# Graph convolution, message passing and gated update over sixteen graphs

A Trainium2 kernel in raw Bass, and a series of changes to it. Each change is traced through the code, then its result is given.

The kernel handles sixteen graphs as eight pairs: a prologue prepares the weights and the first pair, and `pair_loop` then runs each pair while it starts the next. The sync engine issues the DMAs; the tensor engine does the matmuls and transposes into eight PSUM banks; the scalar, vector and pool engines do the normalisations, splits and gates. `split3` forms a product from high and low halves, so each entry of `weight_halves` is converted by `weights_hi` on the scalar engine and completed by `weights_lo` on the vector engine. All order between engines comes from counting semaphores: `after(pair, s)` gives the count for slot `s` of a pair, and `w_hi` and `w_lo` count weight entries in index order. PSUM banks are shared between stages, for example banks 4 and 5 for the x1 transposes and the messages.

## The inputs

The reference program's inputs, by name, type and shape:

~~~text
x: float32 [16, 512, 128]
adj: float32 [16, 512, 512]
L0_gnn_W: float32 [128, 128]
L0_gnn_b: float32 [128]
L1_gnn_w_se: float32 [3, 128]
L1_gnn_b_se: float32 [3]
L1_gnn_conv1_w: float32 [128, 128, 1]
L1_gnn_bn1_g: float32 [128]
L1_gnn_bn1_b: float32 [128]
L1_gnn_bn1_m: float32 [128]
L1_gnn_bn1_v: float32 [128]
L1_gnn_conv2_w: float32 [128, 128, 17]
L1_gnn_bn2_g: float32 [128]
L1_gnn_bn2_b: float32 [128]
L1_gnn_bn2_m: float32 [128]
L1_gnn_bn2_v: float32 [128]
L1_gnn_w_msg: float32 [128, 128]
L1_gnn_b_msg: float32 [128]
L1_gnn_w_ih: float32 [384, 256]
L1_gnn_b_ih: float32 [384]
L1_gnn_w_hh: float32 [384, 128]
L1_gnn_b_hh: float32 [384]
~~~

## The kernel

This version passes the check below. Parts that the changes do not touch are left out, as marked.

~~~python
from contextlib import ExitStack
import concourse.bass as bass
from concourse import mybir
FP32 = mybir.dt.float32
FP32R = mybir.dt.float32r
ACT = mybir.ActivationFunctionType
ALU = mybir.AluOpType
G, N, D, TAPS, SE = 16, 512, 128, 17, 3
P = 128
NB = N // P
PAIRS = G // 2
HALO = TAPS // 2
TAP_GROUPS = -(-TAPS // 3)
PRODUCTS = (TAP_GROUPS,) * 3 + (TAPS // 3,)
PADDED = N + 2 * HALO + 2
WIN = N + 2 * HALO
EPS = 1e-5
COLUMNS = {"wmsgT": D, "wseT": SE, "coef": 8, "bih": 3, "bhh": 3, "bn": 8}
DIST_ROWS = 8 * SE
def distance_factors():
    import numpy as np
    hi, lo, minus = (1, 0, 0), (-1, 1, 0), (0, 0, -1)
# ... lines 23 to 29 left out
def after(pair, slot):
    return pair * 2 + (slot + 1)
def loaded(pair):
    return (pair + 1) * 16
def of_pair(pair, step, steps):
    return pair * steps + (step + 1)
def gnn_kernel(nc, t, out):
    ctx = ExitStack()
    with ctx:
        def sb(name, shape, dt=FP32):
            return ctx.enter_context(nc.sbuf_tensor(name, shape, dt))
        def sem(name):
            return ctx.enter_context(nc.semaphore(name))
# ... lines 43 to 63 left out
        def two(name, shape, dt=FP32):
            return [sb(f"{name}{s}", shape, dt) for s in range(2)]
# ... lines 66 to 111 left out
        ps = ctx.enter_context(nc.psum_tensor("ps", [P, 8, N], FP32))
        X1_BANK, MSG_BANK, Y1_BANK, ADJ_BANK, Y_BANK = (4, 5), (4, 5), (6, 3), (4, 5), (4, 5)
        CONV1_BANK, EMBED_BANK, GATHER_BANK = 6, 7, (6, 7)
        GATE_R, GATE_Z, GATE_HN, GATE_IN = range(4)
        def bank(i):
            return ps[:, i, :]
        first_in, columns_in, staged_in, taps_in = sem("first_in"), sem("columns_in"), sem("staged_in"), sem("taps_in")
        b0_in, bmsg_in, bse_in = sem("b0_in"), sem("bmsg_in"), sem("bse_in")
        wse_ok, taps_step, w_hi, w_lo = sem("wse_ok"), sem("taps_step"), sem("w_hi"), sem("w_lo")
        fold_ok, fold_step = sem("fold_ok"), sem("fold_step")
        half_ok, fold_var, fold_pow = sem("half_ok"), sem("fold_var"), sem("fold_pow")
        halo_ok, bse_zero, tap_zero = sem("halo_ok"), sem("bse_zero"), sem("tap_zero")
        adjN_in = sem("adjN_in")
        adjT_in = [sem(f"adjT_in{s}") for s in range(2)]
        xT_in = [sem(f"xT_in{s}") for s in range(2)]
        xN_in = [sem(f"xN_in{s}") for s in range(2)]
        out_stored = [sem(f"out_stored{s}") for s in range(2)]
        deg_ok, deg1_ok, dinv_ok, y_mm, yd_ok, l0_mm, z1_ok, z2_ok, z3_ok, y0_ok = (sem(x) for x in (
            "deg_ok deg1_ok dinv_ok y_mm yd_ok l0_mm z1_ok z2_ok z3_ok y0_ok").split())
        mv_ok, var_ok, rstd_ok, shift_ok, x1N_ok = (sem(x) for x in "mv_ok var_ok rstd_ok shift_ok x1N_ok".split())
        x1_mm, x1T_ok, x1h_ok, x1l_ok, c1_mm, h_ok, s_mm, sqr_ok, slin_ok, msg_mm, mb_ok, msg_ok = (sem(x) for x in (
            "x1_mm x1T_ok x1h_ok x1l_ok c1_mm h_ok s_mm sqr_ok slin_ok msg_mm mb_ok msg_ok").split())
# ... lines 134 to 149 left out
        def pair_loop(eng, body):
            body(0, 0, first=True)
            with eng.Fori(1, PAIRS - 2, 2) as pair:
                body(pair, 1)
                body(pair + 1, 0)
            body(PAIRS - 1, 1, last=True)
        @block.sync
        def _(sync):
            def load_features(pair, s, reuse):
                g = bass.ds(pair * 2 + s, 1)
                if reuse:
                    sync.wait_ge(y_mm, after(pair - 1, s))
                sync.dma_start(xT[s][:], t["xT"][g].rearrange("a p n -> p (a n)")).then_inc(xT_in[s], 16)
            def load_nodes(pair, s, reuse):
                g = bass.ds(pair * 2 + s, 1)
                if reuse:
                    sync.wait_ge(y0_ok, after(pair - 1, s))
                sync.dma_start(xN[s][:], t["xN"][g].rearrange("a (b p) n -> p (a b) n", p=P)).then_inc(xN_in[s], 16)
            def load_degrees(pair, s, reuse):
                if reuse:
                    sync.wait_ge(deg_ok, pair * 2 + s)
                sync.dma_start(adjN[:], t["adjN"][bass.ds(pair * 2 + s, 1)].rearrange("a (b p) n -> p (a b) n", p=P)).then_inc(adjN_in, 16)
            def load_edges(pair, s, reuse):
                if reuse:
                    sync.wait_ge(em_ok, after(pair - 1, s))
                sync.dma_start(adjT[s][:], t["adjT"][bass.ds(pair * 2 + s, 1)].rearrange("a (b p) n -> p (a b) n", p=P)).then_inc(adjT_in[s], 16)
            def store(pair, s):
                sync.wait_ge(out_ok, after(pair, s))
                sync.dma_start(out[bass.ds(pair * 2 + s, 1)].rearrange("a (b p) d -> p (a b) d", p=P), outN[s][:]).then_inc(out_stored[s], 16)
            def body(pair, par, first=False, last=False):
                if not last:
                    load_degrees(pair + 1, 0, True)
                    for s in range(2):
                        load_features(pair + 1, s, True)
                        load_nodes(pair + 1, s, True)
                    load_degrees(pair + 1, 1, True)
                if not first:
                    store(pair - 1, 0)
                    store(pair - 1, 1)
                if not last:
                    load_edges(pair + 1, 0, True)
                    load_edges(pair + 1, 1, True)
            sync.dma_start(first_weights[:], t["first_weights"]).then_inc(first_in, 16)
            load_degrees(0, 0, False)
            load_features(0, 0, False)
            load_edges(0, 0, False)
            load_features(0, 1, False)
            load_degrees(0, 1, True)
            sync.dma_start(columns[:], t["columns"]).then_inc(columns_in, 16)
            sync.dma_start(b0_rep[:], t["b0"].partition_broadcast(P)).then_inc(b0_in, 16)
            load_nodes(0, 0, False)
            load_edges(0, 1, False)
            sync.dma_start(staged, t["staged"]).then_inc(staged_in, 16)
            sync.wait_ge(bse_zero, 1)
            sync.dma_start(bse_col[0:DIST_ROWS, :], t["bse"]).then_inc(bse_in, 16)
            load_nodes(0, 1, False)
            sync.dma_start(w2[:, 0:TAPS, :], t["w2T"]).then_inc(taps_in, 16)
            sync.dma_start(bmsg_rep[:], t["bmsg"].partition_broadcast(P)).then_inc(bmsg_in, 16)
            pair_loop(sync, body)
            for s in range(2):
                store(PAIRS - 1, s)
            for s in range(2):
                sync.wait_ge(out_stored[s], 16 * PAIRS)
        @block.tensor
        def _(pe):
            def split3(o, wh, wl, parts, start, stop):
                nc.tensor.matmul(o, wh, parts[0], start=start, stop=False)
                nc.tensor.matmul(o, wh, parts[1], start=False, stop=False)
                return nc.tensor.matmul(o, wl, parts[0], start=False, stop=stop)
            def first_layer_in(pair, s):
                pe.wait_ge(xT_in[s], loaded(pair))
                for b in range(NB):
                    mm = nc.tensor.matmul(bank(Y_BANK[s])[:, b * D:(b + 1) * D], xT[s][:, b * P:(b + 1) * P], w0T,
                                          start=True, stop=True)
                mm.then_inc(y_mm, 1)
            def first_layer_adj(pair, s):
                pe.wait_ge(adjT_in[s], loaded(pair))
                pe.wait_ge(yd_ok, after(pair, s))
                for nb in range(NB):
                    for mb in range(NB):
                        mm = nc.tensor.matmul(bank(ADJ_BANK[s])[:, nb * D:(nb + 1) * D], adjT[s][:, mb, nb * P:(nb + 1) * P],
                                              yd[s][:, mb, :], start=mb == 0, stop=mb == NB - 1)
                mm.then_inc(l0_mm, 1)
            def transpose_x1(pair, s):
                pe.wait_ge(x1N_ok, after(pair, s))
                for b in range(NB):
                    mm = nc.tensor.transpose(bank(X1_BANK[s])[:, b * P:(b + 1) * P], x1N[s][:, b, :], ident)
                mm.then_inc(x1_mm, 1)
            def x1_products(pair, par, s, first):
                xs = (x1h[par][s], x1l[par][s])
                pe.wait_ge(x1h_ok, after(pair, s))
                pe.wait_ge(x1l_ok, after(pair, s))
                if s == 0 and not first:
                    pe.wait_ge(nml_ok, after(pair - 1, 1))
                    pe.wait_ge(nmh_ok, after(pair - 1, 1))
                if s == 1:
                    pe.wait_ge(h_ok, after(pair, 0))
                split3(bank(CONV1_BANK), w1h[:], w1l[:], xs, True, True).then_inc(c1_mm, 1)
                if s == 1:
                    pe.wait_ge(sqr_ok, after(pair, 0))
                    pe.wait_ge(slin_ok, after(pair, 0))
                split3(bank(EMBED_BANK), wseh[:], wsel[:], xs, True, True).then_inc(s_mm, 1)
                pe.wait_ge(x1T_ok, after(pair, s))
                for b in range(NB):
                    mm = nc.tensor.matmul(bank(MSG_BANK[s])[:, b * D:(b + 1) * D], x1T[par][s][:, b * P:(b + 1) * P], wmsgT,
                                          start=True, stop=True)
                mm.then_inc(msg_mm, 1)
            def conv2(pair, product, first):
                hi, lo, hi_ok, lo_ok, offset = (
                    (diff2h, diff2l, diff2h_ok, diff2l_ok, 0), (sum1h, sum1l, sum1h_ok, sum1l_ok, 1),
                    (diff1h, diff1l, diff1h_ok, diff1l_ok, 1), (diff2h, diff2l, diff2h_ok, diff2l_ok, 1))[product]
                pe.wait_ge(hi_ok, after(pair, 1))
                pe.wait_ge(lo_ok, after(pair, 1))
                if first:
                    pe.wait_ge(w_hi, X1_WEIGHTS + product + 1)
                    pe.wait_ge(w_lo, X1_WEIGHTS + product + 1)
                else:
                    pe.wait_ge((tr_ok, tz_ok, q1_ok, out_ok)[product], after(pair - 1, 1))
# ... lines 268 to 297 left out
            def cols(g):
                return slice(g * D, (g + 1) * D)
            def gate(pair, par, s, g):
                if g == GATE_R:
                    pe.wait_ge(xch_ok, after(pair, s))
                    pe.wait_ge(xcl_ok, after(pair, s))
                    pe.wait_ge(nmh_ok, after(pair, s))
                    pe.wait_ge(nml_ok, after(pair, s))
                if s == 1:
                    pe.wait_ge((tr_ok, tz_ok)[g], after(pair, 0))
                split3(bank(g), whhh[:, cols(g)], whhl[:, cols(g)], (x1h[par][s], x1l[par][s]), True, False)
                split3(bank(g), wihh[:, 0, cols(g)], wihl[:, 0, cols(g)], (xch[s][:], xcl[s][:]), False, False)
                split3(bank(g), wihh[:, 1, cols(g)], wihl[:, 1, cols(g)], (nmh[s][:], nml[s][:]), False, True).then_inc((r_mm, z_mm)[g], 1)
            def gates_n(pair, par, s):
                if s == 1:
                    pe.wait_ge(q1_ok, after(pair, 0))
                split3(bank(GATE_HN), whhh[:, cols(2)], whhl[:, cols(2)], (x1h[par][s], x1l[par][s]), True, True).then_inc(hn_mm, 1)
                if s == 1:
                    pe.wait_ge(q2_ok, after(pair, 0))
                split3(bank(GATE_IN), wihh[:, 0, cols(2)], wihl[:, 0, cols(2)], (xch[s][:], xcl[s][:]), True, False)
                split3(bank(GATE_IN), wihh[:, 1, cols(2)], wihl[:, 1, cols(2)], (nmh[s][:], nml[s][:]), False, True).then_inc(in_mm, 1)
            def transpose_y1(pair, s):
                pe.wait_ge(y1_ok, after(pair, s))
                for b in range(NB):
                    mm = nc.tensor.transpose(bank(Y1_BANK[s])[:, b * P:(b + 1) * P], y1[s][:, b * P:(b + 1) * P], ident)
                mm.then_inc(y1_mm, 1)
            def body(pair, par, first=False, last=False):
# ... lines 325 to 342 left out
                if first:
                    pe.wait_ge(w_hi, GATE_WEIGHTS)
                    pe.wait_ge(w_lo, GATE_WEIGHTS)
                gate(pair, par, 0, GATE_R)
                gate(pair, par, 0, GATE_Z)
                if not last:
                    transpose_x1(pair + 1, 0)
                gates_n(pair, par, 0)
                if not last:
                    x1_products(pair + 1, 1 - par, 0, False)
                    transpose_x1(pair + 1, 1)
                gate(pair, par, 1, GATE_R)
                if not last:
                    x1_products(pair + 1, 1 - par, 1, False)
                gate(pair, par, 1, GATE_Z)
                gates_n(pair, par, 1)
                if not last:
                    pe.wait_ge(h_ok, after(pair + 1, 1))
                else:
                    pe.wait_ge(nml_ok, after(pair, 1))
                transpose_y1(pair, 0)
            pe.wait_ge(first_in, 16)
            for s in range(2):
                first_layer_in(0, s)
                first_layer_adj(0, s)
            transpose_x1(0, 0)
            pe.wait_ge(w_hi, X1_WEIGHTS)
            pe.wait_ge(w_lo, X1_WEIGHTS)
            pe.wait_ge(columns_in, 16)
            x1_products(0, 0, 0, True)
            transpose_x1(0, 1)
            x1_products(0, 0, 1, True)
            pair_loop(pe, body)
            transpose_y1(PAIRS - 1, 1)
        @block.scalar
        def _(act):
            def scaled_blocks(out_, src, rs, sh):
                for b in range(NB):
                    i = nc.scalar.activation(out_[:, b, :], src[:, b, :], ACT.Identity, bias=sh[:, b:b + 1], scale=rs[:, b:b + 1])
                return i
            def degree(pair, s):
                act.wait_ge(adjN_in, (pair * 2 + (s + 1)) * 16)
                for b in range(NB):
                    i = nc.scalar.activation(adjN[:, b, :], adjN[:, b, :], ACT.Copy, accum_out=deg[s][:, b:b + 1])
                i.then_inc(deg_ok, 1)
            def weights_hi(start, stop):
                for dst, src, factor in weight_halves[start:stop]:
                    nc.scalar.activation(dst[0], src, ACT.Copy, scale=factor).then_inc(w_hi, 1)
            def x1_norm(pair, s):
                act.wait_ge(shift_ok, after(pair, s))
                scaled_blocks(x1N[s], y0[s], rstd[s], shift[s]).then_inc(x1N_ok, 1)
            def x1_out(pair, par, s, reuse):
                act.wait_ge(x1_mm, after(pair, s))
                if reuse:
                    act.wait_ge(y1_ok, after(pair - 2, s))
                nc.scalar.activation(x1T[par][s], bank(X1_BANK[s]), ACT.Copy).then_inc(x1T_ok, 1)
                nc.scalar.activation(x1h[par][s], bank(X1_BANK[s]), ACT.Copy).then_inc(x1h_ok, 1)
            def conv1_out(pair, s, first):
                act.wait_ge(c1_mm, after(pair, s))
                if not first:
                    act.wait_ge(sum1_ok, after(pair - 1, s))
                    act.wait_ge(diff1_ok, after(pair - 1, s))
                    act.wait_ge(diff2_ok, after(pair - 1, s))
                nc.scalar.activation(hT[s][:, HALO:HALO + N], bank(CONV1_BANK), ACT.Relu, bias=bn_fac[:, 1:2],
                                     scale=bn_fac[:, 0:1]).then_inc(h_ok, 1)
            def window_hi(pair, s, src, dst, src_ok, dst_ok, first):
                act.wait_ge(src_ok, after(pair, s))
                if not first:
                    act.wait_ge(c2_mm, of_pair(pair - 1, 3, 4))
                nc.scalar.activation(dst[:, s].rearrange("p e i -> p i e"), src.rearrange("p (i e) -> p i e", e=2),
                                     ACT.Copy).then_inc(dst_ok, 1)
            def embed_out(pair, s, first):
                act.wait_ge(s_mm, after(pair, s))
                if not first:
                    act.wait_ge(dL_ok, after(pair - 1, s))
                nc.scalar.activation(sqr[s][:], bank(EMBED_BANK), ACT.Square, bias=bse_col[:, 0:1]).then_inc(sqr_ok, 1)
                nc.scalar.activation(slin[s][:], bank(EMBED_BANK), ACT.Identity, bias=bse_lin[:, 0:1], scale=coef[:, 1:2]).then_inc(slin_ok, 1)
            def message_out(pair, s):
                act.wait_ge(mb_ok, after(pair, s))
                nc.scalar.activation(msg[s][:], mb_[s][:], ACT.Relu).then_inc(msg_ok, 1)
# ... lines 423 to 435 left out
            def conv2_out(pair, s, first):
                act.wait_ge(gc_step, of_pair(pair, 5, 6))
                if not first:
                    act.wait_ge(in_mm, after(pair - 1, s))
                nc.scalar.activation(xch[s][:], gc[s], ACT.Relu, bias=bn_fac[:, 3:4]).then_inc(xch_ok, 1)
                nc.scalar.activation(xcT[s], gc[s], ACT.Relu, bias=bn_fac[:, 3:4]).then_inc(xc_ok, 1)
            def gather_out(pair, s):
                act.wait_ge(nm_mm, after(pair, s))
                nc.scalar.activation(nmh[s][:], bank(GATHER_BANK[s]), ACT.Copy).then_inc(nmh_ok, 1)
            def gate_r_out(pair, s, first):
                act.wait_ge(r_mm, after(pair, s))
                if not first:
                    act.wait_ge(y1_ok, after(pair - 1, s))
                nc.scalar.activation(tr[s], bank(GATE_R), ACT.Tanh, bias=gbias[:, 0:1], scale=0.5).then_inc(tr_ok, 1)
            def gate_z_out(pair, s):
                act.wait_ge(z_mm, after(pair, s))
                nc.scalar.activation(tz[s], bank(GATE_Z), ACT.Tanh, bias=gbias[:, 1:2], scale=0.5).then_inc(tz_ok, 1)
            def new_state(pair, s):
                act.wait_ge(q2_ok, after(pair, s))
                nc.scalar.activation(nT[s], q2[s], ACT.Tanh, bias=bih[:, 2:3]).then_inc(n_ok, 1)
# ... lines 456 to 488 left out
                    window_hi(pair + 1, 1, diff2[1][:], diff2h, diff2_ok, diff2h_ok, False)
                    message_out(pair + 1, 0)
                gate_z_out(pair, 1)
                if not last:
                    window_hi(pair + 1, 0, sum1[0][:], sum1h, sum1_ok, sum1h_ok, False)
                    window_hi(pair + 1, 0, diff1[0][:], diff1h, diff1_ok, diff1h_ok, False)
                    window_hi(pair + 1, 1, sum1[1][:], sum1h, sum1_ok, sum1h_ok, False)
                    window_hi(pair + 1, 1, diff1[1][:], diff1h, diff1_ok, diff1h_ok, False)
                new_state(pair, 1)
            degree(0, 0)
            degree(0, 1)
            act.wait_ge(staged_in, 16)
            act.wait_ge(wse_ok, 1)
            weights_hi(0, X1_WEIGHTS)
            x1_norm(0, 0)
            act.wait_ge(taps_in, 16)
            act.wait_ge(tap_zero, 1)
            weights_hi(X1_WEIGHTS, X1_WEIGHTS + 1)
            x1_out(0, 0, 0, False)
            act.wait_ge(fold_ok, 1)
            act.wait_ge(halo_ok, 2)
            act.wait_ge(bse_in, 16)
            conv1_out(0, 0, True)
            x1_norm(0, 1)
            x1_out(0, 0, 1, False)
            embed_out(0, 0, True)
            window_hi(0, 0, diff2[0][:], diff2h, diff2_ok, diff2h_ok, True)
            conv1_out(0, 1, True)
            embed_out(0, 1, True)
            window_hi(0, 1, diff2[1][:], diff2h, diff2_ok, diff2h_ok, True)
            message_out(0, 0)
            act.wait_ge(taps_step, 3)
            weights_hi(X1_WEIGHTS + 1, X1_WEIGHTS + 3)
            for s in range(2):
                window_hi(0, s, sum1[s][:], sum1h, sum1_ok, sum1h_ok, True)
                window_hi(0, s, diff1[s][:], diff1h, diff1_ok, diff1h_ok, True)
            weights_hi(X1_WEIGHTS + 3, GATE_WEIGHTS)
            pair_loop(act, body)
            for s in range(2):
                out_norm(PAIRS - 1, s, True)
        @block.vector
        def _(dve):
            def blocks(x):
                return x.rearrange("p (b d) -> p b d", b=NB)
            def norm(pair, s, src, m, st, rs, sh, mv_ok, var_ok, rstd_ok, shift_ok):
# ... lines 534 to 539 left out
                dve.wait_ge(mv_ok, after(pair, s))
                nc.vector.tensor_scalar(rs[s][:], m[s][:, :, 1], EPS, None, ALU.add).then_inc(var_ok, 1)
            def norm_shift(pair, s, m, rs, sh, rstd_ok, shift_ok):
                dve.wait_ge(rstd_ok, after(pair, s))
                nc.vector.scalar_tensor_tensor(sh[s][:], m[s][:, :, 0], -1.0, rs[s][:], ALU.mult, ALU.mult).then_inc(shift_ok, 1)
            def degree(pair, s):
                dve.wait_ge(deg_ok, after(pair, s))
                nc.vector.tensor_scalar(deg[s][:], deg[s][:], 1.0, None, ALU.add).then_inc(deg1_ok, 1)
            def scale_in(pair, s, reuse):
                dve.wait_ge(dinv_ok, after(pair, s))
                dve.wait_ge(y_mm, after(pair, s))
                if reuse:
                    dve.wait_ge(out_stored[s], loaded(pair - 2))
                nc.vector.tensor_tensor(yd[s][:], blocks(bank(Y_BANK[s])), dinv[s][:].unsqueeze(2).to_broadcast([P, NB, D]),
                                        ALU.mult).then_inc(yd_ok, 1)
            def first_layer_out(pair, s):
                dve.wait_ge(l0_mm, after(pair, s))
                nc.vector.tensor_tensor(z1[s][:], blocks(bank(ADJ_BANK[s])), yd[s][:], ALU.add).then_inc(z1_ok, 1)
            def first_layer_sum(pair, s):
                dve.wait_ge(z3_ok, after(pair, s))
                dve.wait_ge(xN_in[s], loaded(pair))
                nc.vector.scalar_tensor_tensor(y0[s][:].rearrange("p b d -> p (b d)"), z3[s][:].rearrange("p b d -> p (b d)"), 0.0,
                                               xN[s][:].rearrange("p b d -> p (b d)"), ALU.max, ALU.add).then_inc(y0_ok, 1)
            def first_layer_norm(pair, s):
                dve.wait_ge(y0_ok, after(pair, s))
                norm(pair, s, y0[s], mv, stats, rstd, shift, mv_ok, var_ok, rstd_ok, shift_ok)
            def x1_lo(pair, par, s):
                dve.wait_ge(x1h_ok, after(pair, s))
                dve.wait_ge(x1T_ok, after(pair, s))
                nc.vector.tensor_tensor(x1l[par][s], x1T[par][s], x1h[par][s].bitcast(FP32), ALU.subtract).then_inc(x1l_ok, 1)
            def window_diff2(pair, s):
                dve.wait_ge(h_ok, after(pair, s))
                nc.vector.tensor_tensor(diff2[s][:], hT[s][:, 0:WIN], hT[s][:, 2:WIN + 2], ALU.subtract).then_inc(diff2_ok, 1)
            def window_lo(pair, s, src, hi, lo, hi_ok, lo_ok):
                dve.wait_ge(hi_ok, after(pair, s))
                nc.vector.tensor_tensor(lo[:, s].rearrange("p e i -> p i e"), src.rearrange("p (i e) -> p i e", e=2),
                                        hi[:, s].bitcast(FP32).rearrange("p e i -> p i e"), ALU.subtract).then_inc(lo_ok, 1)
            def dist_rows(pair, s):
                dve.wait_ge(sqr_ok, after(pair, s))
                dve.wait_ge(slin_ok, after(pair, s))
                nc.vector.scalar_tensor_tensor(su[s][:], sqr[s][:], coef[:, 0:1], slin[s][:], ALU.mult, ALU.add).then_inc(su_ok, 1)
                dve.wait_ge(su_ok, after(pair, s))
                nc.vector.tensor_copy(suh[:], su[s][:]).then_inc(suh_ok, 1)
                nc.vector.tensor_scalar(suR[s][:], su[s][:], coef[:, 3:4], coef[:, 4:5], ALU.mult, ALU.add).then_inc(suR_ok, 1)
                nc.vector.tensor_scalar(suL[s][:], su[s][:], coef[:, 6:7], coef[:, 7:8], ALU.mult, ALU.add).then_inc(suL_ok, 1)
            def dist_operands(pair, s):
                dve.wait_ge(suh_ok, after(pair, s))
                dve.wait_ge(suR_ok, after(pair, s))
                nc.vector.scalar_tensor_tensor(dR[s][:], suh[:].bitcast(FP32), coef[:, 2:3], suR[s][:], ALU.mult, ALU.add).then_inc(dR_ok, 1)
                dve.wait_ge(suL_ok, after(pair, s))
                nc.vector.scalar_tensor_tensor(dL[s][:], suh[:].bitcast(FP32), coef[:, 5:6], suL[s][:], ALU.mult, ALU.add).then_inc(dL_ok, 1)
            def message_out(pair, s, first):
                dve.wait_ge(msg_mm, after(pair, s))
                if not first:
                    dve.wait_ge(nm_mm, after(pair - 1, s))
                nc.vector.tensor_tensor(mb_[s][:], blocks(bank(MSG_BANK[s])), bmsg_rep[:].unsqueeze(1).to_broadcast([P, NB, D]),
                                        ALU.add).then_inc(mb_ok, 1)
            def mask(pair, s):
                dve.wait_ge(exp_ok, after(pair, s))
                nc.vector.tensor_tensor(em[s], em[s], adjT[s][:], ALU.mult).then_inc(em_ok, 1)
            def half(v, odd):
                return v.rearrange("p s (t e) -> p s t e", e=2)[:, :, :, odd]
            def combine(pair, par, step, first):
                product, odd, factor, before = ((1, 0, bn_fac[:, 2:3], None), (1, 1, bn_fac[:, 2:3], None), (2, 0, bn_fac[:, 2:3], 0),
                                                (2, 1, bn_minus[:], 1), (0, 0, bn_fac[:, 2:3], 2), (3, 1, bn_fac[:, 2:3], 3))[step]
                dve.wait_ge(c2_mm, of_pair(pair, product, 4))
                if before is not None:
                    dve.wait_ge(gc_step, of_pair(pair, before, 6))
                elif step == 0 and not first:
                    dve.wait_ge(xcl_ok, after(pair - 1, 1))
                added = x1T_pair[par][:] if before is None else gc_pair[:]
                nc.vector.scalar_tensor_tensor(half(gc_pair[:], odd), bank(product).rearrange("p (s t) -> p s t", s=2), factor,
                                               half(added, odd), ALU.mult, ALU.add).then_inc(gc_step, 1)
            def xc_lo(pair, s):
                dve.wait_ge(xc_ok, after(pair, s))
                dve.wait_ge(xch_ok, after(pair, s))
                nc.vector.tensor_tensor(xcl[s][:], xcT[s], xch[s][:].bitcast(FP32), ALU.subtract).then_inc(xcl_ok, 1)
            def nm_lo(pair, s):
                dve.wait_ge(nmh_ok, after(pair, s))
                nc.vector.tensor_tensor(nml[s][:], bank(GATHER_BANK[s]), nmh[s][:].bitcast(FP32), ALU.subtract).then_inc(nml_ok, 1)
            def gate_r_out(pair, s):
                dve.wait_ge(tr_ok, after(pair, s))
                nc.vector.tensor_scalar(tr1[s], tr[s], 1.0, 0.5, ALU.add, ALU.mult).then_inc(tr1_ok, 1)
            def new_state_in(pair, s):
                dve.wait_ge(tr1_ok, after(pair, s))
                dve.wait_ge(hn_mm, after(pair, s))
                nc.vector.scalar_tensor_tensor(q1[s], bank(GATE_HN), bhh[:, 2:3], tr1[s], ALU.add, ALU.mult).then_inc(q1_ok, 1)
                dve.wait_ge(q1_ok, after(pair, s))
                dve.wait_ge(in_mm, after(pair, s))
                nc.vector.tensor_tensor(q2[s], bank(GATE_IN), q1[s], ALU.add).then_inc(q2_ok, 1)
            def state_out(pair, s):
                dve.wait_ge(e1_ok, after(pair, s))
                nc.vector.scalar_tensor_tensor(e2[s], tz[s], 1.0, e1[s], ALU.add, ALU.mult).then_inc(e2_ok, 1)
                dve.wait_ge(e2_ok, after(pair, s))
                dve.wait_ge(e3_ok, after(pair, s))
                nc.vector.scalar_tensor_tensor(y1[s], e2[s], 0.5, e3[s], ALU.mult, ALU.add).then_inc(y1_ok, 1)
            def second_norm(pair, s):
                dve.wait_ge(y1_mm, after(pair, s))
                norm(pair, s, blocks(bank(Y1_BANK[s])), mv1, stats1, rstd1, shift1, mv1_ok, var1_ok, rstd1_ok, shift1_ok)
            def second_shift(pair, s):
                norm_shift(pair, s, mv1, rstd1, shift1, rstd1_ok, shift1_ok)
            def first_shift(pair, s):
                norm_shift(pair, s, mv, rstd, shift, rstd_ok, shift_ok)
            def body(pair, par, first=False, last=False):
                if not first:
                    second_norm(pair - 1, 0)
                dist_operands(pair, 0)
                if not first:
                    second_shift(pair - 1, 0)
                    state_out(pair - 1, 1)
                message_out(pair, 1, first)
                dist_rows(pair, 1)
                if not first:
                    second_norm(pair - 1, 1)
                dist_operands(pair, 1)
                if not first:
                    second_shift(pair - 1, 1)
                combine(pair, par, 0, first)
                combine(pair, par, 1, first)
                if not last:
                    degree(pair + 1, 0)
                mask(pair, 0)
                combine(pair, par, 2, first)
                combine(pair, par, 3, first)
                combine(pair, par, 4, first)
                mask(pair, 1)
# ... lines 666 to 674 left out
                if not last:
                    first_layer_out(pair + 1, 0)
                    first_layer_sum(pair + 1, 0)
                    first_layer_out(pair + 1, 1)
                    first_layer_norm(pair + 1, 0)
                    first_shift(pair + 1, 0)
                nm_lo(pair, 1)
                if not last:
                    first_layer_sum(pair + 1, 1)
                    first_layer_norm(pair + 1, 1)
                gate_r_out(pair, 0)
                if not last:
                    x1_lo(pair + 1, 1 - par, 0)
                    first_shift(pair + 1, 1)
                new_state_in(pair, 0)
                if not last:
                    x1_lo(pair + 1, 1 - par, 1)
                    window_diff2(pair + 1, 0)
                state_out(pair, 0)
                if not last:
                    message_out(pair + 1, 0, False)
                    window_lo(pair + 1, 0, diff2[0][:], diff2h, diff2l, diff2h_ok, diff2l_ok)
                    window_diff2(pair + 1, 1)
                    dist_rows(pair + 1, 0)
                    window_lo(pair + 1, 1, diff2[1][:], diff2h, diff2l, diff2h_ok, diff2l_ok)
                gate_r_out(pair, 1)
                if not last:
                    window_lo(pair + 1, 0, sum1[0][:], sum1h, sum1l, sum1h_ok, sum1l_ok)
                new_state_in(pair, 1)
                if not last:
                    window_lo(pair + 1, 1, sum1[1][:], sum1h, sum1l, sum1h_ok, sum1l_ok)
            def small_weights():
                dve.wait_ge(columns_in, 16)
                nc.vector.tensor_copy(wse_rep[:, 0:DIST_ROWS].rearrange("p (a b) -> p a b", b=SE),
                                      wseT.unsqueeze(1).to_broadcast([P, DIST_ROWS // SE, SE])).then_inc(wse_ok, 1)
                bn4 = bn.rearrange("p (l k) -> p k l", l=2)
                fac = bn_fac[:].rearrange("p (l k) -> p k l", l=2)
                nc.vector.tensor_scalar(bn_tmp[:, 0:2], bn4[:, 3, :], EPS, None, ALU.add).then_inc(fold_var, 1)
                nc.vector.tensor_tensor(gbias2[:, 0:2], bih[:, 0:2], bhh[:, 0:2], ALU.add).then_inc(fold_step, 1)
                dve.wait_ge(fold_step, 1)
                nc.vector.tensor_scalar(gbias[:, 0:2], gbias2[:, 0:2], 0.5, None, ALU.mult).then_inc(fold_step, 1)
                dve.wait_ge(fold_pow, 1)
                nc.vector.tensor_tensor(fac[:, 0, :], bn4[:, 0, :], bn_tmp[:, 0:2], ALU.mult).then_inc(fold_step, 1)
                dve.wait_ge(fold_step, 3)
                nc.vector.tensor_tensor(bn_tmp[:, 2:4], bn4[:, 2, :], fac[:, 0, :], ALU.mult).then_inc(fold_step, 1)
                nc.vector.tensor_scalar(bn_minus[:], bn_fac[:, 2:3], -1.0, None, ALU.mult).then_inc(fold_step, 1)
                dve.wait_ge(fold_step, 5)
                nc.vector.tensor_tensor(fac[:, 1, :], bn4[:, 1, :], bn_tmp[:, 2:4], ALU.subtract).then_inc(fold_step, 1)
                dve.wait_ge(bse_in, 16)
                nc.vector.tensor_tensor(bse_lin[:], bse_col[:], coef[:, 1:2], ALU.mult).then_inc(fold_ok, 1)
            def tap_sums():
                dve.wait_ge(taps_in, 16)
                dve.wait_ge(tap_zero, 1)
                nc.vector.tensor_tensor(w2_plus, w2[:, 0::3, :], w2[:, 2::3, :], ALU.add).then_inc(taps_step, 1)
                dve.wait_ge(taps_step, 1)
                nc.vector.tensor_tensor(w2_minus, w2_plus, w2[:, 1::3, :], ALU.subtract).then_inc(taps_step, 1)
                dve.wait_ge(taps_step, 2)
                nc.vector.tensor_tensor(w2_plus, w2_plus, w2[:, 1::3, :], ALU.add).then_inc(taps_step, 1)
            def weights_lo(start, stop):
                for i, ((hi, lo), whole, factor) in enumerate(weight_halves[start:stop]):
                    dve.wait_ge(w_hi, start + i + 1)
                    nc.vector.scalar_tensor_tensor(lo, whole, factor, hi.bitcast(FP32), ALU.mult, ALU.subtract).then_inc(w_lo, 1)
            nc.vector.memset(wse_rep[:], 0.0)
            degree(0, 0)
            scale_in(0, 0, False)
            degree(0, 1)
            first_layer_out(0, 0)
            scale_in(0, 1, False)
            small_weights()
            first_layer_sum(0, 0)
            first_layer_norm(0, 0)
            first_layer_out(0, 1)
            weights_lo(0, X1_WEIGHTS)
            first_shift(0, 0)
            first_layer_sum(0, 1)
            first_layer_norm(0, 1)
            x1_lo(0, 0, 0)
            first_shift(0, 1)
            tap_sums()
            weights_lo(X1_WEIGHTS, X1_WEIGHTS + 1)
            window_diff2(0, 0)
            x1_lo(0, 0, 1)
            dve.wait_ge(bmsg_in, 16)
            message_out(0, 0, True)
            window_lo(0, 0, diff2[0][:], diff2h, diff2l, diff2h_ok, diff2l_ok)
            window_diff2(0, 1)
            dist_rows(0, 0)
            window_lo(0, 1, diff2[1][:], diff2h, diff2l, diff2h_ok, diff2l_ok)
            for s in range(2):
                window_lo(0, s, sum1[s][:], sum1h, sum1l, sum1h_ok, sum1l_ok)
            weights_lo(X1_WEIGHTS + 1, GATE_WEIGHTS)
            pair_loop(dve, body)
            state_out(PAIRS - 1, 1)
            for s in range(2):
                second_norm(PAIRS - 1, s)
                second_shift(PAIRS - 1, s)
        @block.gpsimd
        def _(pool):
            def rsqrt(tile, ready, done):
                pool.wait_ge(*ready)
                nc.gpsimd.tensor_tensor(tile, tile, neg_half[:, 0:tile.shape[1]], ALU.pow).then_inc(done, 1)
            def degrees(pair, s):
                pool.wait_ge(deg1_ok, after(pair, s))
                nc.gpsimd.tensor_tensor(dinv[s][:], deg[s][:], neg_half[:], ALU.pow).then_inc(dinv_ok, 1)
            def first_layer_scale(pair, s):
                pool.wait_ge(z1_ok, after(pair, s))
                nc.gpsimd.tensor_tensor(z2[s][:], z1[s][:], dinv[s][:].unsqueeze(2).to_broadcast([P, NB, D]), ALU.mult).then_inc(z2_ok, 1)
            def first_layer_bias(pair, s):
                pool.wait_ge(z2_ok, after(pair, s))
                nc.gpsimd.tensor_tensor(z3[s][:], z2[s][:], b0_rep[:].unsqueeze(1).to_broadcast([P, NB, D]), ALU.add).then_inc(z3_ok, 1)
            def first_rsqrt(pair, s):
                rsqrt(rstd[s][:], (var_ok, after(pair, s)), rstd_ok)
            def second_rsqrt(pair, s):
                rsqrt(rstd1[s][:], (var1_ok, after(pair, s)), rstd1_ok)
            def windows(pair, s, kind, first):
                pool.wait_ge(h_ok, after(pair, s))
                if kind == "sum1":
                    if not first:
                        pool.wait_ge(sum1l_ok, after(pair - 1, s))
                    nc.gpsimd.tensor_tensor(sum1[s][:], hT[s][:, 0:WIN], hT[s][:, 1:WIN + 1], ALU.add).then_inc(sum1_ok, 1)
                else:
                    nc.gpsimd.tensor_tensor(diff1[s][:], hT[s][:, 1:WIN + 1], hT[s][:, 0:WIN], ALU.subtract).then_inc(diff1_ok, 1)
# ... lines 797 to 800 left out
            def state_minus(pair, s, par):
                pool.wait_ge(n_ok, after(pair, s))
                nc.gpsimd.tensor_tensor(e1[s], x1T[par][s], nT[s], ALU.subtract).then_inc(e1_ok, 1)
            def state_plus(pair, s, par):
                pool.wait_ge(e1_ok, after(pair, s))
                nc.gpsimd.tensor_tensor(e3[s], x1T[par][s], nT[s], ALU.add).then_inc(e3_ok, 1)
            def body(pair, par, first=False, last=False):
                diff1_lo(pair, 0)
# ... lines 809 to 829 left out
                    windows(pair + 1, 1, "sum1", False)
                    windows(pair + 1, 1, "diff1", False)
            nc.gpsimd.memset(bse_col[:], 0.0).then_inc(bse_zero, 1)
            nc.gpsimd.memset(w2[:, TAPS:, :], 0.0).then_inc(tap_zero, 1)
            nc.gpsimd.memset(neg_half[:], -0.5).then_inc(half_ok, 1)
            for tile in hT:
                nc.gpsimd.memset(tile[:, 0:HALO], 0.0)
                nc.gpsimd.memset(tile[:, HALO + N:PADDED], 0.0).then_inc(halo_ok, 1)
            pool.wait_ge(half_ok, 1)
            for s in range(2):
                degrees(0, s)
            pool.wait_ge(b0_in, 16)
            for s in range(2):
                first_layer_scale(0, s)
                first_layer_bias(0, s)
                if s == 0:
                    rsqrt(bn_tmp[:, 0:2], (fold_var, 1), fold_pow)
                first_rsqrt(0, s)
            windows(0, 0, "sum1", True)
            windows(0, 0, "diff1", True)
            windows(0, 1, "sum1", True)
            windows(0, 1, "diff1", True)
            pair_loop(pool, body)
            state_minus(PAIRS - 1, 1, 1)
            state_plus(PAIRS - 1, 1, 1)
            for s in range(2):
                second_rsqrt(PAIRS - 1, s)
def kernel(**inputs):
# ... lines 858 to 861 left out
    L = {k[len("L1_gnn_"):]: v for k, v in a.items() if k.startswith("L1_gnn_")}
    arrays = {
# ... lines 864 to 870 left out
        "bse": np.tile(L["b_se"], DIST_ROWS // SE)[:, None],
# ... lines 872 to 874 left out
    t = {k[3:]: nc.dram_tensor(k, v.shape, mybir.dt.from_np(v.dtype), kind="ExternalInput").ap() for k, v in arrays.items()}
    out = nc.dram_tensor("out", (G, N, D), FP32, kind="ExternalOutput").ap()
# ... lines 877 to 880 left out
~~~

## The check

Each version is built for the chip and then run in the instruction-level simulator with its race detector on. The run must end, and the outputs must be finite and agree with the reference within bounds. A version can fail by a data race (a PSUM bank conflict among them), a semaphore race, a deadlock, NaN or inf, wrong values, a read of memory that it has not written, or a refusal by the build. The simulator fills memory that was never written with NaN and refuses most reads of bytes that still belong to an earlier tile.

## Change 1, to the kernel above

~~~diff
--- before.py
+++ after.py
@@ -364,14 +364,15 @@
             pe.wait_ge(first_in, 16)
             for s in range(2):
                 first_layer_in(0, s)
+            for s in range(2):
                 first_layer_adj(0, s)
             transpose_x1(0, 0)
+            transpose_x1(0, 1)
             pe.wait_ge(w_hi, X1_WEIGHTS)
             pe.wait_ge(w_lo, X1_WEIGHTS)
             pe.wait_ge(columns_in, 16)
-            x1_products(0, 0, 0, True)
-            transpose_x1(0, 1)
-            x1_products(0, 0, 1, True)
+            for s in range(2):
+                x1_products(0, 0, s, True)
             pair_loop(pe, body)
             transpose_y1(PAIRS - 1, 1)
         @block.scalar
@@ -505,11 +506,13 @@
             act.wait_ge(tap_zero, 1)
             weights_hi(X1_WEIGHTS, X1_WEIGHTS + 1)
             x1_out(0, 0, 0, False)
+            act.wait_ge(taps_step, 3)
+            weights_hi(X1_WEIGHTS + 1, X1_WEIGHTS + 2)
             act.wait_ge(fold_ok, 1)
             act.wait_ge(halo_ok, 2)
             act.wait_ge(bse_in, 16)
+            x1_norm(0, 1)
             conv1_out(0, 0, True)
-            x1_norm(0, 1)
             x1_out(0, 0, 1, False)
             embed_out(0, 0, True)
             window_hi(0, 0, diff2[0][:], diff2h, diff2_ok, diff2h_ok, True)
@@ -517,8 +520,7 @@
             embed_out(0, 1, True)
             window_hi(0, 1, diff2[1][:], diff2h, diff2_ok, diff2h_ok, True)
             message_out(0, 0)
-            act.wait_ge(taps_step, 3)
-            weights_hi(X1_WEIGHTS + 1, X1_WEIGHTS + 3)
+            weights_hi(X1_WEIGHTS + 2, X1_WEIGHTS + 3)
             for s in range(2):
                 window_hi(0, s, sum1[s][:], sum1h, sum1_ok, sum1h_ok, True)
                 window_hi(0, s, diff1[s][:], diff1h, diff1_ok, diff1h_ok, True)
@@ -735,17 +737,17 @@
                     dve.wait_ge(w_hi, start + i + 1)
                     nc.vector.scalar_tensor_tensor(lo, whole, factor, hi.bitcast(FP32), ALU.mult, ALU.subtract).then_inc(w_lo, 1)
             nc.vector.memset(wse_rep[:], 0.0)
-            degree(0, 0)
-            scale_in(0, 0, False)
-            degree(0, 1)
+            for s in range(2):
+                degree(0, s)
+                scale_in(0, s, False)
+            small_weights()
             first_layer_out(0, 0)
-            scale_in(0, 1, False)
-            small_weights()
             first_layer_sum(0, 0)
             first_layer_norm(0, 0)
             first_layer_out(0, 1)
             weights_lo(0, X1_WEIGHTS)
             first_shift(0, 0)
+            tap_sums()
             first_layer_sum(0, 1)
             first_layer_norm(0, 1)
             x1_lo(0, 0, 0)
@@ -762,7 +764,7 @@
             window_lo(0, 1, diff2[1][:], diff2h, diff2l, diff2h_ok, diff2l_ok)
             for s in range(2):
                 window_lo(0, s, sum1[s][:], sum1h, sum1l, sum1h_ok, sum1l_ok)
-            weights_lo(X1_WEIGHTS + 1, GATE_WEIGHTS)
+            weights_lo(X1_WEIGHTS + 2, GATE_WEIGHTS)
             pair_loop(dve, body)
             state_out(PAIRS - 1, 1)
             for s in range(2):
@@ -838,12 +840,11 @@
             pool.wait_ge(half_ok, 1)
             for s in range(2):
                 degrees(0, s)
+            rsqrt(bn_tmp[:, 0:2], (fold_var, 1), fold_pow)
             pool.wait_ge(b0_in, 16)
             for s in range(2):
                 first_layer_scale(0, s)
                 first_layer_bias(0, s)
-                if s == 0:
-                    rsqrt(bn_tmp[:, 0:2], (fold_var, 1), fold_pow)
                 first_rsqrt(0, s)
             windows(0, 0, "sum1", True)
             windows(0, 0, "diff1", True)
~~~

The change reorders the prologue on four engines, adds an earlier `tap_sums()` call, and moves the start of the last `weights_lo` range. Two things are to be checked: whether `w2_plus` and `w2_minus` stay unchanged once `taps_step` has reached 3, and whether the `weights_lo` ranges together write every low half once, so that `w_lo` reaches `GATE_WEIGHTS`.

The vector engine now calls `tap_sums()` twice: after `first_shift(0, 0)`, and on the kept line after `first_shift(0, 1)`. The first call brings `taps_step` to 3. The scalar engine then passes `act.wait_ge(taps_step, 3)` and converts entry `X1_WEIGHTS + 1`, the one for the sum1 windows; the wait shows that its source is a tap sum, for these windows `w2_plus`.

The second call starts by writing `w2_plus` again, and its waits on `taps_in` and `tap_zero` were met before. The vector engine's latest news from the scalar engine is the `x1T_ok` and `x1h_ok` of `x1_lo(0, 0, 0)`, posted by `x1_out(0, 0, 0, False)`, which stands in front of that conversion. Nothing holds the write until the conversion has read its source, so `w2_plus` does not stay unchanged and the two accesses race.

The `weights_lo` ranges are `0` to `X1_WEIGHTS`, `X1_WEIGHTS` to `X1_WEIGHTS + 1`, and `X1_WEIGHTS + 2` to `GATE_WEIGHTS`. Entry `X1_WEIGHTS + 1` is in none, and `w_lo` ends at `GATE_WEIGHTS - 1`, so `pe.wait_ge(w_lo, GATE_WEIGHTS)` could never pass. That wait lies inside the pair loop; the overwrite is in the prologue and is met first.

Verdict: it fails with a data race.

Result: the version failed with a data race.

~~~text
RaceCondition: Single-core race (core 0)
WRITE(em) without proper synchronization with prior op READ(em) which is Activation instruction #18, but this WRITE is only synchronized with Activation instructions through #17.
Prior Instruction I-1402 : ACT Activation wait:S[taps_step]>=3 out=[dt.float32r@w2h_set+768:[[2944, 128], [1, 768]]] in=[dt.float32@em_set+2304:[[4096, 128], [1, 768]], 0, 0.5, 0] func=ActivationFunctionType.Copy  update:S[w_hi]++1
Current Instruction I-1959 : DVE TensorTensor wait:S[tap_zero]>=1 out=[dt.float32@em_set+2304:[[4096, 128], [1, 768]]] in=[dt.float32@em_set:[[4096, 128], [384, 6], [1, 128]], dt.float32@em_set+256:[[4096, 128], [384, 6], [1, 128]]] op=AluOpType.add  update:S[taps_step]++1
~~~

## Change 2, to the kernel above

~~~diff
--- before.py
+++ after.py
@@ -364,14 +364,15 @@
             pe.wait_ge(first_in, 16)
             for s in range(2):
                 first_layer_in(0, s)
+            for s in range(2):
                 first_layer_adj(0, s)
             transpose_x1(0, 0)
+            transpose_x1(0, 1)
             pe.wait_ge(w_hi, X1_WEIGHTS)
             pe.wait_ge(w_lo, X1_WEIGHTS)
             pe.wait_ge(columns_in, 16)
-            x1_products(0, 0, 0, True)
-            transpose_x1(0, 1)
-            x1_products(0, 0, 1, True)
+            for s in range(2):
+                x1_products(0, 0, s, True)
             pair_loop(pe, body)
             transpose_y1(PAIRS - 1, 1)
         @block.scalar
@@ -505,11 +506,13 @@
             act.wait_ge(tap_zero, 1)
             weights_hi(X1_WEIGHTS, X1_WEIGHTS + 1)
             x1_out(0, 0, 0, False)
+            act.wait_ge(taps_step, 3)
+            weights_hi(X1_WEIGHTS + 1, X1_WEIGHTS + 2)
             act.wait_ge(fold_ok, 1)
             act.wait_ge(halo_ok, 2)
             act.wait_ge(bse_in, 16)
+            x1_norm(0, 1)
             conv1_out(0, 0, True)
-            x1_norm(0, 1)
             x1_out(0, 0, 1, False)
             embed_out(0, 0, True)
             window_hi(0, 0, diff2[0][:], diff2h, diff2_ok, diff2h_ok, True)
@@ -517,8 +520,7 @@
             embed_out(0, 1, True)
             window_hi(0, 1, diff2[1][:], diff2h, diff2_ok, diff2h_ok, True)
             message_out(0, 0)
-            act.wait_ge(taps_step, 3)
-            weights_hi(X1_WEIGHTS + 1, X1_WEIGHTS + 3)
+            weights_hi(X1_WEIGHTS + 2, X1_WEIGHTS + 3)
             for s in range(2):
                 window_hi(0, s, sum1[s][:], sum1h, sum1_ok, sum1h_ok, True)
                 window_hi(0, s, diff1[s][:], diff1h, diff1_ok, diff1h_ok, True)
@@ -735,23 +737,22 @@
                     dve.wait_ge(w_hi, start + i + 1)
                     nc.vector.scalar_tensor_tensor(lo, whole, factor, hi.bitcast(FP32), ALU.mult, ALU.subtract).then_inc(w_lo, 1)
             nc.vector.memset(wse_rep[:], 0.0)
-            degree(0, 0)
-            scale_in(0, 0, False)
-            degree(0, 1)
+            for s in range(2):
+                degree(0, s)
+                scale_in(0, s, False)
+            small_weights()
             first_layer_out(0, 0)
-            scale_in(0, 1, False)
-            small_weights()
             first_layer_sum(0, 0)
             first_layer_norm(0, 0)
             first_layer_out(0, 1)
             weights_lo(0, X1_WEIGHTS)
             first_shift(0, 0)
+            tap_sums()
             first_layer_sum(0, 1)
             first_layer_norm(0, 1)
             x1_lo(0, 0, 0)
             first_shift(0, 1)
-            tap_sums()
-            weights_lo(X1_WEIGHTS, X1_WEIGHTS + 1)
+            weights_lo(X1_WEIGHTS, X1_WEIGHTS + 2)
             window_diff2(0, 0)
             x1_lo(0, 0, 1)
             dve.wait_ge(bmsg_in, 16)
@@ -762,7 +763,7 @@
             window_lo(0, 1, diff2[1][:], diff2h, diff2l, diff2h_ok, diff2l_ok)
             for s in range(2):
                 window_lo(0, s, sum1[s][:], sum1h, sum1l, sum1h_ok, sum1l_ok)
-            weights_lo(X1_WEIGHTS + 1, GATE_WEIGHTS)
+            weights_lo(X1_WEIGHTS + 2, GATE_WEIGHTS)
             pair_loop(dve, body)
             state_out(PAIRS - 1, 1)
             for s in range(2):
@@ -838,12 +839,11 @@
             pool.wait_ge(half_ok, 1)
             for s in range(2):
                 degrees(0, s)
+            rsqrt(bn_tmp[:, 0:2], (fold_var, 1), fold_pow)
             pool.wait_ge(b0_in, 16)
             for s in range(2):
                 first_layer_scale(0, s)
                 first_layer_bias(0, s)
-                if s == 0:
-                    rsqrt(bn_tmp[:, 0:2], (fold_var, 1), fold_pow)
                 first_rsqrt(0, s)
             windows(0, 0, "sum1", True)
             windows(0, 0, "diff1", True)
~~~

The change reorders the prologue, putting both x1 transposes before the x1 products, running `tap_sums` earlier, and redividing the `weights_hi` and `weights_lo` ranges. Two things are to be checked: whether those ranges split every entry once and in an order matching the `w_hi` and `w_lo` counts, and whether `x1_norm(0, 1)` can run before `conv1_out(0, 0, True)` without a circular wait.

The `weights_hi` ranges break at `X1_WEIGHTS`, `X1_WEIGHTS + 1`, `X1_WEIGHTS + 2`, `X1_WEIGHTS + 3` and `GATE_WEIGHTS`; the `weights_lo` ranges break at `X1_WEIGHTS`, `X1_WEIGHTS + 2` and `GATE_WEIGHTS`. Each list runs through every index once, in rising order. Entry `i` of `weights_lo` waits for `w_hi` at `i + 1`, so each count names a converted entry. `tap_sums()` is called once, ahead of `x1_lo(0, 0, 0)`, so the scalar wait for `taps_step` 3 is met.

`x1_norm(0, 1)` needs `shift_ok` 2 from `first_shift(0, 1)`. Ahead of that, `x1_lo(0, 0, 0)` needs only `x1_out(0, 0, 0, False)`, which the scalar engine has already done. `conv1_out(0, 0, True)` needs `c1_mm` 1 from behind `transpose_x1(0, 1)`, and that transpose needs `x1N_ok` 2; posting it first keeps the order open.

`small_weights()` now precedes `first_layer_out(0, 0)` and waits for `fold_pow`. The pool engine posts it right after `degrees(0, 1)`, whose `deg1_ok` 2 comes from an earlier vector call, and no longer behind `z1_ok`. Every wait has a reachable post.

Verdict: it passes the check.

Result: the version passed the check.

## Change 3, on top of change 2

~~~diff
--- before.py
+++ after.py
@@ -371,8 +371,9 @@
             pe.wait_ge(w_hi, X1_WEIGHTS)
             pe.wait_ge(w_lo, X1_WEIGHTS)
             pe.wait_ge(columns_in, 16)
-            for s in range(2):
-                x1_products(0, 0, s, True)
+            x1_products(0, 0, 0, True)
+            transpose_x1(0, 1)
+            x1_products(0, 0, 1, True)
             pair_loop(pe, body)
             transpose_y1(PAIRS - 1, 1)
         @block.scalar
~~~

The change replaces the prologue's loop over `x1_products` with two calls and places a `transpose_x1(0, 1)` between them. Two things are to be checked: whether the tensor engine writes `X1_BANK[1]` only when `x1_out(0, 0, 1, False)` cannot be reading it, and whether `x1_mm` rises once per transpose that a later `x1_out` counts on.

`X1_BANK[1]` is bank 5. The version it starts from already calls `transpose_x1(0, 1)` right after `transpose_x1(0, 0)`, and that line stays, so the new call writes bank 5 a second time. Its only wait, `x1N_ok` 2, was met for the first write.

The reader is `x1_out(0, 0, 1, False)`, which waits for `x1_mm` at `after(0, 1)` = 2. The first two transposes give that count. The scalar engine also passed `c1_mm` 1 in `conv1_out(0, 0, True)`, but that is posted by the first product of `x1_products(0, 0, 0, True)`, with the embed and message matmuls still to come before the repeated transpose. No semaphore orders the repeated write against the scalar read of bank 5. The data would be the same, yet the Trainium skill, on its page "PSUM — Partial Sum Buffer", says that two engines in one bank and quadrant at once collide, whichever bytes they touch. The version fails there.

The repeat also lifts `x1_mm` to 3. That equals `after(1, 0)`, so the next pair's first copy would no longer wait for its own transpose; this comes later, in the loop.

Verdict: it fails with a data race.

Result: the version failed with a data race.

~~~text
PsumBankConflict: PSUM bank conflict (core 0): Activation READ(ps) and the earlier PE WRITE(ps) both use PSUM bank 5, partitions 0-31, and nothing orders them: the earlier instruction is PE instruction #62 and engine Activation is only synchronized with PE instructions through #51. Two engines may not access one 2048-byte PSUM bank within the same 32-partition quadrant at the same time, reads included and whether or not their bytes overlap (here partitions 0-127 on PE and 0-127 on Activation): the bank is one single-ported RAM per partition and the hardware does not arbitrate. On trn2 the NEFF runs to completion and NRT reports TRAINIUM_NC_ERROR_TYPE_PSUM_COLLISION (NRT_EXEC_COMPLETED_WITH_ERR, code 1004), a colliding read can return corrupted data and a colliding Activation or DVE write is mostly dropped; measured for every pairing of a PE write, an Activation read or write and a DVE read or write in one block, clean across quadrants and across banks. Order the two with a semaphore wait, or put them on different banks. (neuron-cc's scheduler fences such pairs, in a pass concourse does not run; Tile serializes the accesses to each PSUM bank.)
[cut]
~~~
